# A change to a kernel

A Trainium2 kernel in raw Bass. Each change is traced through the code before it is run; then its result is given, and at the end why.

## The inputs

From the reference program:

~~~python
kernel_name = 'mk_decoder_preln_d4_seqx_r8_3357f6'
~~~

The reference program's inputs, by name, type and shape:

~~~text
x: float32 [8, 128, 128]
ctx_1024: float32 [8, 128, 128]
mask_BxSxS2_bf0: bool [8, 128, 128]
L0_attn_Wq: float32 [128, 1024]
L0_attn_Wkv: float32 [128, 64]
L0_attn_null_kv: float32 [64]
L0_attn_Wout: float32 [1024, 128]
L0_xattn_Wk: float32 [128, 128]
L0_xattn_bk: float32 [128]
L0_xattn_Wq: float32 [128, 128]
L0_xattn_bq: float32 [128]
L0_xattn_Wv: float32 [128, 128]
L0_xattn_bv: float32 [128]
L0_xattn_W1: float32 [128, 512]
L0_xattn_b1: float32 [512]
L0_xattn_W2: float32 [512, 128]
L0_xattn_b2: float32 [128]
L0_ffn_w_gate: float32 [512, 128]
L0_ffn_w_up: float32 [512, 128]
L0_ffn_w_down: float32 [128, 512]
L1_attn_in_proj_w: float32 [644, 128]
L1_attn_conv_w: float32 [384, 4]
L1_attn_conv_b: float32 [384]
L1_attn_init_states: float32 [4, 64, 64]
L1_attn_dt_bias: float32 [4]
L1_attn_A_log: float32 [4]
L1_attn_D: float32 [4]
L1_attn_norm_w: float32 [256]
L1_attn_out_proj_w: float32 [128, 256]
L1_xattn_wq_w: float32 [128, 128]
L1_xattn_wq_b: float32 [128]
L1_xattn_wk_w: float32 [128, 128]
L1_xattn_wk_b: float32 [128]
L1_xattn_wv_w: float32 [128, 128]
L1_xattn_wv_b: float32 [128]
L1_xattn_wo_w: float32 [128, 128]
L1_xattn_wo_b: float32 [128]
L1_ffn_router_scale: float32 [128]
L1_ffn_router_w: float32 [128, 8]
L1_ffn_gating_w: float32 [8, 2, 256, 128]
L1_ffn_linear_w: float32 [8, 256, 128]
L1_ffn_per_expert_scale: float32 [8]
L2_attn_Wq: float32 [128, 768]
L2_attn_Wk: float32 [128, 768]
L2_attn_Wv: float32 [128, 1536]
L2_attn_Wg: float32 [128, 1536]
L2_attn_Wo: float32 [1536, 128]
L2_attn_conv_q: float32 [768, 4]
L2_attn_conv_k: float32 [768, 4]
L2_attn_conv_v: float32 [1536, 4]
L2_attn_Wgk: float32 [128, 12]
L2_attn_Wb: float32 [128, 12]
L2_attn_b_b: float32 [12]
L2_attn_A_log: float32 [12]
L2_attn_dt_bias: float32 [12]
L2_attn_g_norm_weight: float32 [128]
L2_xattn_w_q: float32 [128, 128]
L2_xattn_b_q: float32 [128]
L2_xattn_w_k: float32 [128, 128]
L2_xattn_b_k: float32 [128]
L2_xattn_w_v: float32 [128, 128]
L2_xattn_b_v: float32 [128]
L2_xattn_w_o: float32 [128, 128]
L2_xattn_b_o: float32 [128]
L2_ffn_router_w: float32 [64, 128]
L2_ffn_correction_bias: float32 [64]
L2_ffn_up_w: float32 [64, 128, 64]
L2_ffn_down_w: float32 [64, 64, 128]
L2_ffn_shared_up_w: float32 [128, 256]
L2_ffn_shared_down_w: float32 [256, 128]
L3_attn_w_r: float32 [128, 128]
L3_attn_w_k: float32 [128, 128]
L3_attn_w_v: float32 [128, 128]
L3_attn_w_g: float32 [128, 128]
L3_attn_w_o: float32 [128, 128]
L3_attn_time_maa_k: float32 [128]
L3_attn_time_maa_v: float32 [128]
L3_attn_time_maa_r: float32 [128]
L3_attn_time_maa_g: float32 [128]
L3_attn_time_decay: float32 [16]
L3_attn_time_faaaa: float32 [16]
L3_attn_ln_g: float32 [128]
L3_attn_ln_b: float32 [128]
L3_xattn_Wq: float32 [128, 128]
L3_xattn_Wk: float32 [128, 128]
L3_xattn_Wv: float32 [128, 128]
L3_xattn_Wo: float32 [128, 128]
L3_ffn_W1: float32 [8, 128, 512]
L3_ffn_b1: float32 [8, 512]
L3_ffn_W2: float32 [8, 512, 128]
L3_ffn_b2: float32 [8, 128]
L3_ffn_Wr: float32 [128, 8]
L3_ffn_br: float32 [8]
~~~

## The kernel

This version passes the check below. Parts that the changes do not touch are left out, as marked.

~~~python
import numpy as np
import concourse.bass as bass
from concourse import mybir
F32 = mybir.dt.float32
BF16 = mybir.dt.bfloat16
U8 = mybir.dt.uint8
ALU = mybir.AluOpType
ACT = mybir.ActivationFunctionType
X = mybir.AxisListType.X
B, T, D = 8, 128, 128
H, HD = 16, 8
TOK = B * T
HALF = 512
# ... lines 14 to 34 left out
class Stage:
# ... lines 36 to 43 left out
    def sb(self, name, shape, dtype=F32):
        return self.nc.alloc_sbuf_tensor(f"{self.name}_{name}", shape, dtype)
    def sem(self, name):
        return self.nc.alloc_semaphore(f"{self.name}_{name}")
class Pack:
    def __init__(self, tile, places, loaded):
        self.tile, self.places, self.loaded = tile, places, loaded
    def __getitem__(self, name):
        at, rows, cols = self.places[name]
# ... lines 53 to 55 left out
def bc(ap, axis, n):
    a = ap.unsqueeze(axis)
    shape = list(a.shape)
    shape[axis] = n
    return a.to_broadcast(shape)
def rows_of(ap, n):
    return ap.rearrange("p (a b) -> p a b", a=n)
def layer_norm(nc, g, st, loads, awaited):
    norm = Norm(nc, g, st, name="first_")
# ... lines 65 to 91 left out
def turn_context(nc, g, loads):
    with Stage(nc, "context") as st:
        ctx = st.sb("ctx", [T, B, D])
        loaded, turned = st.sem("loaded"), st.sem("turned")
# ... lines 96 to 132 left out
class Norm:
    def __init__(self, nc, g, st, ahead=False, name="norm_"):
        self.nc, self.g = nc, g
        name = "ahead_" if ahead else name
        (self.var_ready, self.rstd_ready, self.h_ready, self.turned, self.hT_kept) = (
            st.sem(name + s) for s in ("var_ready", "rstd_ready", "h_ready", "turned", "hT_kept"))
        self.stats, self.moments, self.var, self.rstd, self.power = g.norm_scratch
        self.rooted, self.scaled, self.kept = 0, 0, 0
# ... lines 141 to 144 left out
    def take_moments(self, dve, half, eps=1e-5):
# ... lines 146 to 156 left out
    def invert(self, pool, half):
        if half < self.rooted:
            return
        b = slice(4 * half, 4 * half + 4)
        pool.wait_ge(self.var_ready, half + 1 - self.rooted)
        self.nc.gpsimd.tensor_tensor(self.rstd[:, b], self.var[:, b], self.power[:, b], ALU.pow).then_inc(self.rstd_ready, 1)
# ... lines 163 to 171 left out
    def turn(self, pe, half, bank):
        if half < self.kept:
            return
        for j in range(4):
            if half >= self.scaled:
                pe.wait_ge(self.h_ready, 4 * (half - self.scaled) + j + 1)
            last = self.nc.tensor.transpose(bank[:, j * T:(j + 1) * T], self.g.h[:, 4 * half + j, :], self.g.ident)
        last.then_inc(self.turned, 1)
# ... lines 180 to 182 left out
    def keep(self, act, half, bank):
        if half < self.kept:
            return
        self.await_turned(act, half)
        self.nc.scalar.activation(self.g.hT[:, half * HALF:(half + 1) * HALF], bank[:], ACT.Copy).then_inc(self.hT_kept, 1)
# ... lines 188 to 190 left out
def multi_query_attention(nc, g, w, st):
    NH, DH, Q = 16, 64, 4
    UNITS = B * NH // Q
    SCALE = DH ** -0.5
    W = T + 2
    norm, ahead = Norm(nc, g, st), Norm(nc, g, st, ahead=True)
    qT, kvT, kv = st.sb("qT", [128, NH // 2, TOK]), st.sb("kvT", [128, B, W]), st.sb("kv", [T, B, DH])
    causal, null_wide = st.sb("causal", [T, W], BF16), st.sb("null_wide", [128, T])
    top, shift, sums, inv = (st.sb(s, [T, 4, Q]) for s in ("top", "shift", "sums", "inv"))
    p, pT, oT = st.sb("p", [T, 4, Q, W]), st.sb("pT", [T, 3, Q * T]), st.sb("oT", [128, 4, 2 * T])
    (made, kept_act, kept_dve, null_ready, null_done, scored, shifted, exped, inverted, normed, turned, pT_kept_act,
     pT_kept_dve, mixed, oT_kept, projected, added) = (
        st.sem(s) for s in ("made", "kept_act", "kept_dve", "null_ready", "null_done", "scored", "shifted", "exped",
                            "inverted", "normed", "turned", "pT_kept_act", "pT_kept_dve", "mixed", "oT_kept",
                            "projected", "added"))
    bank = g.bank
    tps, oT_bank, out_bank = bank[6], bank[7][:, 0:2 * T], bank[7][:, 2 * T:3 * T]
# ... lines 208 to 213 left out
    def part(i):
# ... lines 215 to 223 left out
        j, half = (Q0.index(i), 0) if i in Q0 else (Q1.index(i), 1)
# ... lines 225 to 230 left out
    with nc.Block() as block:
# ... lines 232 to 252 left out
        def _(pe):
# ... lines 254 to 267 left out
            def scores(s):
# ... lines 269 to 281 left out
                for a in range(2):
                    nc.tensor.matmul(bank[k + a][:, 0:2 * W], g.ident_bf[:], bc(causal[:], 1, 2), start=True, stop=False,
                                     skip_group_check=True)
                for j in range(2):
                    for a in range(2):
                        last = nc.tensor.matmul(bank[k + a][:, j * W:(j + 1) * W],
                                                qT[64 * a:64 * a + 64, 2 * q + j, n * T:(n + 1) * T],
                                                kvT[64 * a:64 * a + 64, n, :], start=False, stop=True,
                                                skip_group_check=True)
                last.then_inc(scored, 1)
            def turn(m):
                pe.wait_ge(normed, m + 1)
                if m >= 1:
                    await_pT(pe, m - 1)
                for i in range(Q):
                    last = nc.tensor.transpose(tps[:, i * T:(i + 1) * T], p[:, m % 4, i, 0:T], g.ident)
                last.then_inc(turned, 1)
            def mix(m):
# ... lines 300 to 308 left out
            def project(h):
                pe.wait_ge(oT_kept, min(2 * h + 3, UNITS))
                if h >= 1:
                    pe.wait_ge(added, h)
                for m in (2 * h, 2 * h + 1):
                    for j in range(2):
                        pair = 2 * (m % 4) + j
                        last = nc.tensor.matmul(out_bank, oT[:, m % 4, j * T:(j + 1) * T],
                                                w["wout"][:, pair * D:(pair + 1) * D],
                                                start=(m % 2 == 0 and j == 0), stop=(m % 2 == 1 and j == 1))
                last.then_inc(projected, 1)
# ... lines 320 to 357 left out
        def _(act):
# ... lines 359 to 364 left out
            def weigh(s):
                act.wait_ge(shifted, s + 1)
                if s >= 4:
                    act.wait_ge(turned, s - 3)
                k = 2 * (s % 3)
                for a in range(2):
                    for j in range(2):
                        i = 2 * a + j
                        last = nc.scalar.activation(p[:, s % 4, i, 0:T + 1], bank[k + a][:, j * W:j * W + T + 1], ACT.Exp,
                                                    bias=shift[:, s % 4, i:i + 1], scale=SCALE,
                                                    accum_out=sums[:, s % 4, i:i + 1])
                last.then_inc(exped, 1)
# ... lines 377 to 401 left out
        def _(dve):
# ... lines 403 to 408 left out
            def keep_values(i, half):
                dve.wait_ge(made, MADE.index(i) + 1)
                nc.vector.tensor_tensor(kv[:, 4 * half:4 * half + 4, :], rows_of(part(i)[:, 0:4 * DH], 4),
                                        bc(w["null_row"][:, 0:DH], 1, 4), ALU.subtract).then_inc(kept_dve, 1)
            def find_shift(s):
                dve.wait_ge(scored, s + 1)
                nc.vector.tensor_reduce(top[:, s % 4, :].rearrange("p (a j) -> p a j", a=2), both_banks(s), X, ALU.max)
                dve.drain()
                nc.vector.tensor_scalar(shift[:, s % 4, :], top[:, s % 4, :], -SCALE, None, ALU.mult).then_inc(shifted, 1)
            def invert(m):
                dve.wait_ge(exped, m + 1)
                nc.vector.reciprocal(inv[:, m % 4, :], sums[:, m % 4, :]).then_inc(inverted, 1)
            def keep_turned(m):
                dve.wait_ge(turned, m + 1)
                if m >= 3:
                    dve.wait_ge(mixed, m - 2)
                nc.vector.tensor_copy(pT[:, m % 3, :], tps[:]).then_inc(pT_kept_dve, 1)
            def keep_mixed(m):
                dve.wait_ge(mixed, m + 1)
                if m >= 4:
                    dve.wait_ge(projected, (m - 4) // 2 + 1)
                nc.vector.tensor_copy(oT[:, m % 4, :], oT_bank).then_inc(oT_kept, 1)
            def add(h):
                dve.wait_ge(projected, h + 1)
                nc.vector.tensor_tensor(g.x[:, h // 2, :], g.x[:, h // 2, :], out_bank, ALU.add).then_inc(added, 1)
# ... lines 434 to 443 left out
            keep_values(VAL0, 0)
# ... lines 445 to 448 left out
            invert(0)
            keep_keys(KV1, 1)
            keep_queries(Q1[1])
            keep_queries(Q1[3])
            invert(1)
            keep_queries(Q1[5])
            keep_queries(Q1[7])
            keep_values(VAL1, 1)
            for s in range(2, UNITS + 6):
                if s % 2 == 1 and 0 <= s - 7:
                    add((s - 7) // 2)
                if s % 2 == 0 and 0 <= s - 3 < UNITS:
                    keep_turned(s - 3)
                if s < UNITS:
                    find_shift(s)
                if 2 <= s - 1 < UNITS:
                    invert(s - 1)
                if 0 <= s - 4 < UNITS:
                    keep_mixed(s - 4)
                if s == 24:
                    dve.drain()
                    ahead.take_moments(dve, 0)
                if s == 29:
                    dve.wait_ge(norm.turned, 2)
# ... lines 473 to 505 stand in the diff
            start_loads(sp, st.loads, [])
        @block.gpsimd
        def _(pool):
            if mask_source is not None:
                pool.wait_ge(g.mask_loaded, 16)
                nc.gpsimd.tensor_scalar(mask_source[0][:], mask_source[1][:], NEG, None, ALU.mult).then_inc(mask_ready, 1)
# ... lines 512 to 537 stand in the diff
                nc.tensor.matmul(k_bank[half][:], w["wk"], half_of(keys_from, half), start=True, stop=True).then_inc(k_made, 1)
            def make_values(half):
                nc.tensor.matmul(v_bank[half][:], g.ident, bc(w["bv"], 1, 4), start=True, stop=False, skip_group_check=True)
                for j in range(4):
                    b = 4 * half + j
                    last = nc.tensor.matmul(v_bank[half][:, j * D:(j + 1) * D], g.ctxT[:, b * T:(b + 1) * T], w["wv"],
                                            start=False, stop=True, skip_group_check=True)
                last.then_inc(v_made, 1)
# ... lines 546 to 610 stand in the diff
            if not keys_here:
                make_keys(0)
            if norm.scaled and not norm.kept:
                norm.turn(pe, 0, hT_bank[0])
            make_values(0)
            if not norm.scaled:
                norm.turn(pe, 0, hT_bank[0])
            if not norm.kept:
                make_queries(0)
# ... lines 620 to 647 stand in the diff
                act.wait_ge(shift_ready, 1)
                act.wait_ge(k_made, 1)
                for r in range(4):
                    nc.scalar.activation(ks[:, r, 0:HALF], k_bank[0][:], ACT.Identity, bias=shift[:, r:r + 1],
                                         scale=g.in_group[:, r:r + 1]).then_inc(k_kept, 1)
            def keep_queries(half):
                act.wait_ge(q_made, half + 1)
                nc.scalar.activation(half_of(qT, half), q_bank[half][:], ACT.Identity, bias=w["bq"]).then_inc(q_kept, 1)
# ... lines 656 to 679 stand in the diff
                keep_keys()
            norm.keep(act, 0, hT_bank[0])
            if not norm.kept:
                keep_queries(0)
            if keys_here:
                keep_keys()
            keep_values(0)
            norm.keep(act, 1, hT_bank[1])
# ... lines 688 to 749 stand in the diff
        g.norm_scaled, g.norm_kept = 1, 1
    return oT, ks
def cross_attention(nc, g, w, st):
    small_head_attention(nc, g, w, st, HD ** -0.5, g.ctxT, out_weight=w["wo"])
def masked_cross_attention(nc, g, w, st):
    mask = st.sb("mask", [T, B, T], BF16)
    small_head_attention(nc, g, w, st, HD ** -0.5, g.ctxT, lambda n: mask[:, n, :], (mask, g.mask8), out_weight=w["wo"])
def attention_with_mlp(nc, g, w, st):
    NJ = 4
    bank = g.bank
    oT, hid = small_head_attention(nc, g, w, st, 1.0, g.hT, lambda n: g.shifted_bf[:, 0, :])
    up, kept, down = st.sem("up"), st.sem("kept"), st.sem("down")
    ahead = Norm(nc, g, st, ahead=True)
    ternary = TernaryWeights(nc, g, st)
    with nc.Block() as block:
        @block.gpsimd
        def _(pool):
            ahead.invert(pool, 0)
        @block.tensor
        def _(pe):
            for m in range(2 * NJ):
                j, half = m % NJ, m // NJ
# ... lines 772 to 775 left out
                nc.tensor.matmul(bank[m % 6][:], w["w1"][:, j * 128:(j + 1) * 128],
                                 oT[:, half * HALF:(half + 1) * HALF], start=True, stop=True).then_inc(up, 1)
# ... lines 778 to 789 left out
        def _(act):
            for m in range(2 * NJ):
                j, half = m % NJ, m // NJ
                act.wait_ge(up, m + 1)
                nc.scalar.activation(hid[:, j, half * HALF:(half + 1) * HALF], bank[m % 6][:], ACT.Gelu,
                                     bias=w["b1"][:, j:j + 1]).then_inc(kept, 1)
        @block.vector
        def _(dve):
            def add(half):
                b = slice(4 * half, 4 * half + 4)
                dve.wait_ge(down, half + 1)
                nc.vector.tensor_tensor(g.x[:, b, :], g.x[:, b, :], rows_of(bank[6 + half][:], 4), ALU.add)
# ... lines 802 to 825 left out
        self.nc.tensor.matmul(bank[:, 0:3], self.g.const["ones"], self.rowsum[:], start=True, stop=True).then_inc(self.means, 1)
# ... lines 827 to 839 left out
class SoftmaxRouter:
    E = 8
    def __init__(self, nc, g, w, st):
        self.nc, self.g, self.w = nc, g, w
        E = self.E
        self.combine = st.sb("combine", [T, B, E])
        self.logit, self.best, self.keep = st.sb("logit", [T, B, E]), st.sb("best", [T, B, 8]), st.sb("keep", [T, B, E])
        self.total, self.combT = st.sb("total", [T, B]), st.sb("combT", [E, TOK])
        self.made, self.centered, self.exped, self.routed, self.combine_turned, self.combT_kept, self.biases = (
            st.sem(s) for s in ("made", "centered", "exped", "routed", "combine_turned", "combT_kept", "biases"))
# ... lines 850 to 876 left out
        for half in range(2):
# ... lines 878 to 880 left out
    def vector(self, dve):
        nc, g, w, E = self.nc, self.g, self.w, self.E
        logit, best, keep, total = self.logit, self.best, self.keep, self.total
# ... lines 884 to 903 left out
        for half in range(2):
            b = slice(4 * half, 4 * half + 4)
            self.nc.vector.tensor_tensor(self.g.x[:, b, :], self.g.x[:, b, :], rows_of(self.g.bank[6 + half][:], 4), ALU.add)
class RenormedRouter:
    E = 8
    def __init__(self, nc, g, w, st):
        self.nc, self.g, self.w = nc, g, w
        E = self.E
# ... lines 912 to 914 left out
        self.logit, self.best, self.keep = st.sb("logit", [T, B, E]), st.sb("best", [T, B, 8]), st.sb("keep", [T, B, E])
        self.total, self.fix = st.sb("total", [T, B]), st.sb("fix", [T, B])
        self.power_set, self.squared, self.rms_ready, self.router_ready, self.made, self.centered, self.exped = (
            st.sem(s) for s in ("power_set", "squared", "rms_ready", "router_ready", "made", "centered", "exped"))
# ... lines 919 to 945 left out
    def vector(self, dve):
        nc, g, w, E = self.nc, self.g, self.w, self.E
        logit, best, keep, total, fix = self.logit, self.best, self.keep, self.total, self.fix
# ... lines 949 to 973 left out
class GroupedRouter:
    E, G, SCALE = 64, 8, 2.5
    def __init__(self, nc, g, w, st):
        self.nc, self.g, self.w = nc, g, w
        E, G = self.E, self.G
        self.combine = st.sb("combine", [T, B, E])
        self.score, self.biased, self.chosen, self.rest = (st.sb(s, [T, B, E]) for s in ("score", "biased", "chosen", "rest"))
# ... lines 981 to 986 left out
    def groups(self, t, half):
# ... lines 988 to 1001 left out
    def score_groups(self, dve, half):
        nc, G = self.nc, self.G
        score, biased, chosen, rest = (self.of(t, half) for t in (self.score, self.biased, self.chosen, self.rest))
# ... lines 1005 to 1020 left out
        nc, G = self.nc, self.G
# ... lines 1022 to 1037 left out
    def choose_experts(self, dve, half):
        nc = self.nc
        biased, rest, best = (self.of(t, half) for t in (self.biased, self.rest, self.best))
# ... lines 1041 to 1046 left out
    def weigh_experts(self, dve, half):
        nc = self.nc
        score, chosen, rest, combine = (self.of(t, half) for t in (self.score, self.chosen, self.rest, self.combine))
# ... lines 1050 to 1063 left out
def many_experts(nc, g, w, st):
    SHARED, TILES, AHEAD, BATCH, RING = 2, 32, 20, 4, 3
    PER_HALF = SHARED + TILES
    UNITS = 2 * PER_HALF
    norm, route = Norm(nc, g, st), GroupedRouter(nc, g, w, st)
    bank = g.bank
# ... lines 1070 to 1075 left out
        st.sem(s) for s in ("hidden", "relued", "squared", "weighed", "summed", "y_kept", "y_turned", "share_turned",
                            "share_kept", "share_written"))
# ... lines 1078 to 1080 left out
        half, j = k // PER_HALF, k % PER_HALF
        return half, j < SHARED, (TILES + j if j < SHARED else j - SHARED)
    def weighed_before(k):
        half, j = k // PER_HALF, k % PER_HALF
        return TILES * half + max(j - SHARED, 0)
    with nc.Block() as block:
# ... lines 1087 to 1196 left out
        def _(dve):
            def weigh(k):
                m = weighed_before(k)
                batch, j = m // BATCH, m % BATCH
                dve.wait_ge(squared, k + 1)
                if j == 0:
                    dve.wait_ge(share_loaded[batch % RING], 32 * (batch // RING + 1))
                nc.vector.tensor_tensor(a[:, k % AHEAD, :], a[:, k % AHEAD, :], share[:, batch % RING, j, :],
                                        ALU.mult).then_inc(weighed, 1)
# ... lines 1206 to 1232 left out
def gated_experts(nc, g, w, st):
    E, TILES = 8, 2
    norm, route = Norm(nc, g, st), RenormedRouter(nc, g, w, st)
    bank = g.bank
    act_out, aT = st.sb("act_out", [128, 2, TILES, HALF]), st.sb("aT", [128, 2, TILES, HALF])
    hidden, activated, gated, summed, added = (st.sem(s) for s in ("hidden", "activated", "gated", "summed", "added"))
# ... lines 1239 to 1242 left out
    with nc.Block() as block:
# ... lines 1244 to 1299 left out
        def _(dve):
# ... lines 1301 to 1309 left out
            def weigh(m):
                half, ex, u = unit(m)
                dve.wait_ge(summed, m + 1)
                dve.drain()
                for b in range(4):
                    seq = 4 * half + b
                    last = nc.vector.scalar_tensor_tensor(g.x[:, seq, :], out[u][:, b * D:(b + 1) * D],
                                                          route.combine[:, seq, ex:ex + 1], g.x[:, seq, :],
                                                          ALU.mult, ALU.add)
                last.then_inc(added, 1)
# ... lines 1320 to 1330 left out
def wide_experts(nc, g, w, st):
    E, TILES = 8, 4
    norm, route = Norm(nc, g, st), SoftmaxRouter(nc, g, w, st)
    bank = g.bank
    rows, shift = st.sb("rows", [E * TILES, 128]), st.sb("shift", [128, E * TILES])
    aT = st.sb("aT", [128, 2, TILES, HALF])
    rows_loaded, rows_turned, shift_kept, hidden, activated, summed, added = (
        st.sem(s) for s in ("rows_loaded", "rows_turned", "shift_kept", "hidden", "activated", "summed", "added"))
# ... lines 1339 to 1411 left out
            def weigh(m):
                half, ex, u = unit(m)
                dve.wait_ge(summed, m + 1)
                dve.drain()
                for b in range(4):
                    seq = 4 * half + b
                    last = nc.vector.scalar_tensor_tensor(g.x[:, seq, :], out[u][:, b * D:(b + 1) * D],
                                                          route.combine[:, seq, ex:ex + 1], g.x[:, seq, :],
                                                          ALU.mult, ALU.add)
                last.then_inc(added, 1)
# ... lines 1422 to 1431 left out
def ternary_ffn(nc, g, w, st):
    INNER, PAIRS = HALF, B // 2
    bank, wq, unit = g.bank, g.ternary_wq, g.ternary_unit
    norm, ahead = Norm(nc, g, st), Norm(nc, g, st, ahead=True)
    peak, inv = st.sb("peak", [T, B]), st.sb("inv", [T, B])
# ... lines 1437 to 1442 left out
    quantised, h_turned, hqT_kept, hidden, silu_ready, prod_ready, inverted, scaled, rounded, prod_turned, prodT_kept, made, added = (
        st.sem(s) for s in ("quantised", "h_turned", "hqT_kept", "hidden", "silu_ready", "prod_ready", "inverted", "scaled",
                            "rounded", "prod_turned", "prodT_kept", "made", "added"))
    gate, up, tps, out = bank[0:2], bank[2:4], g.bank_bf[4:6], bank[6:8]
# ... lines 1447 to 1483 left out
            def project(q):
                for u in range(2):
                    pe.wait_ge(prodT_kept, 2 * q + u + 1)
                    if q >= 1:
                        pe.wait_ge(added, 2 * q + u - 1)
                    for j in range(4):
                        last = nc.tensor.matmul(out[u][:, 0:D], prodT[:, u, j, :], wq[:, 2, j * D:(j + 1) * D],
                                                start=(j == 0), stop=(j == 3))
                    last.then_inc(made, 1)
# ... lines 1493 to 1575 left out
            def add(q):
                for n in (2 * q, 2 * q + 1):
                    dve.wait_ge(made, n + 1)
                    nc.vector.scalar_tensor_tensor(g.x[:, n, :], out[n % 2][:, 0:D], out_scale[:, n:n + 1], g.x[:, n, :],
                                                   ALU.mult, ALU.add).then_inc(added, 1)
# ... lines 1581 to 1602 left out
def time_mix(nc, g, w, st):
    bank = g.bank
    QUARTERS, PAIR, GROUP = B // 2, 2 * T, 4
    norm, ahead = Norm(nc, g, st), Norm(nc, g, st, ahead=True)
# ... lines 1607 to 1609 left out
    kT, gateT = st.sb("kT", [D, TOK]), st.sb("gateT", [D, TOK])
    rs, values = st.sb("rs", [D, GROUP, TOK]), st.sb("values", [T, B, H, 4 * HD])
    slots = values[:].rearrange("p b (j s) (t d) -> p b j (s t) d", s=4, d=HD)[:, :, :, 0::5, :]
# ... lines 1613 to 1625 left out
     var_ready, rstd_ready, rstd_turned, rstdT_kept, spread, scaled, gated, made, added) = (st.sem(x) for x in names)
    R, K, V, G = range(4)
    turn_bank, r_bank, k_bank, v_bank, g_bank = bank[0:2], (bank[2], bank[7]), (bank[3], bank[6]), (bank[4], bank[7]), bank[6:8]
    score, y_bank, c_bank, small_bank, last_bank = bank[0:4], bank[4], bank[5], bank[6], (bank[7], *bank[0:3])
# ... lines 1630 to 1688 left out
            def scores(n, tiles):
                if n % 4 == 0:
                    pe.wait_ge(r_kept, n // 4 + 1)
                    pe.wait_ge(k_kept, n // 4 + 1)
                for j in tiles:
                    if n >= 1:
                        pe.wait_ge(decayed, GROUP * (n - 1) + j + 1)
                    nc.tensor.matmul(score[j][:], kT[32 * j:32 * j + 32, n * T:(n + 1) * T],
                                     rs[32 * j:32 * j + 32, :, n * T:(n + 1) * T], start=True, stop=True).then_inc(scored, 1)
# ... lines 1698 to 1709 left out
            def center(q):
                if q >= 1:
                    pe.wait_ge(c_kept, q)
                pe.wait_ge(y_kept, q + 1)
                nc.tensor.matmul(c_bank[:, 0:PAIR], centering[:], yT[:, q % 2, :], start=True, stop=True).then_inc(c_made, 1)
# ... lines 1715 to 1736 left out
            def project(q):
                pe.wait_ge(gated, q + 1)
                for i in range(2):
                    last = nc.tensor.matmul(last_bank[q][:, PAIR + i * D:PAIR + (i + 1) * D], z[:, q % 2, i * T:(i + 1) * T], w["w_o"],
                                            start=True, stop=True)
                last.then_inc(made, 1)
# ... lines 1743 to 1811 left out
            def keep_values(half):
                act.wait_ge(cleared, half + 1)
                act.wait_ge(v_made, half + 1)
                nc.scalar.activation(slots[:, 4 * half:4 * half + 4].rearrange("p b j s d -> p (b j) s d"),
                                     v_bank[half][:].rearrange("p (m s d) -> p m s d", s=4, d=HD), ACT.Copy).then_inc(v_kept, 1)
# ... lines 1817 to 1919 left out
            def add(q):
                dve.wait_ge(made, q + 1)
                b = slice(2 * q, 2 * q + 2)
                nc.vector.tensor_tensor(g.x[:, b, :], g.x[:, b, :], rows_of(last_bank[q][:, PAIR:2 * PAIR], 2),
                                        ALU.add).then_inc(added, 1)
# ... lines 1925 to 1971 left out
def state_space(nc, g, w, st):
    norm = Norm(nc, g, st)
    NH, DH, DS, TAPS = 4, 64, 64, 4
    DI = NH * DH
    bank = g.bank
    raw = st.sb("raw", [128, 4, B, T + TAPS - 1])
# ... lines 1978 to 1981 left out
    rows = (128, 128, DS, DS)
    proj, raw_kept, convolved, z_made, z_kept, dt_made, pads_set, abs_ready, e_ready, u_ready, log_ready, rate_ready = (
        st.sem(x) for x in ("proj", "raw_kept", "convolved", "z_made", "z_kept", "dt_made", "pads_set", "abs_ready",
                            "e_ready", "u_ready", "log_ready", "rate_ready"))
# ... lines 1986 to 2084 left out
    staged, exponents, prods, decay_ready, pairs, summed, y_made, rms_ready, y_ready, y_turned, yT_kept, made, added = (
        st.sem(x) for x in ("staged", "exponents", "prods", "decay_ready", "pairs", "summed", "y_made", "rms_ready", "y_ready",
                            "y_turned", "yT_kept", "made", "added"))
    heads = lambda t: t.rearrange("p (h d) -> p h d", h=NH)
    mixed, seg, xps, yps, out = bank[0:2], bank[2:4], bank[4:6], bank[6], bank[7]
# ... lines 2090 to 2211 left out
def delta_rule(nc, g, w, st):
    norm, ahead = Norm(nc, g, st), Norm(nc, g, st, ahead=True)
    NH, DK, DV, TAPS, G, NB = 12, 64, 128, 4, 4, 32
# ... lines 2215 to 2217 left out
    bank, banks = g.bank, g.banks
    TILES = [M for M in range(8 * GROUPS) if M < 8 or M % 8 < 4]
# ... lines 2220 to 2239 left out
    AT, PT, R = (st.sb(x, [T, B, G, T]) for x in ("AT", "PT", "R"))
# ... lines 2241 to 2264 left out
     var_ready, rstd_ready, gated, o_turned, yT_kept, out_made, added) = (st.sem(x) for x in names)
# ... lines 2266 to 2369 left out
                last = nc.gpsimd.tensor_copy(pick[:, i, 2 * i:2 * i + 2], g.const["half"])
# ... lines 2371 to 2399 left out
            def project(M):
                hg, m = M // 8, M % 8
                if M == 0:
                    norm.await_kept(pe, 0)
                if hg == 0:
                    if m >= 3:
                        tile_read(pe, M - 3)
                elif m < 2:
                    pe.wait_ge(p_ready, B * hg)
                else:
                    tile_read(pe, M - 2)
                for half in range(2):
                    if M == 0 and half == 1:
                        norm.await_kept(pe, 1)
                    last = nc.tensor.matmul(bank[pair_at(M) + half], weights_of(M)[0], g.hT[:, half * HALF:(half + 1) * HALF],
                                            start=True, stop=True)
                last.then_inc(proj, 1)
# ... lines 2417 to 3061 left out
    g.banks = nc.alloc_psum_tensor("banks", [128, 8, HALF], F32)
    g.bank = [g.banks[:, n, :] for n in range(8)]
# ... lines 3064 to 3254 left out
~~~

## The check

Each version is built for the chip and then run in the instruction-level simulator with its race detector on. The run must end, and the outputs must be finite and agree with the reference within bounds. A version can fail by a data race, a semaphore race, a deadlock, NaN or inf, wrong values, a read of memory that it has not written, or a refusal by the build. The simulator fills memory that was never written with NaN and refuses most reads of bytes that still belong to an earlier tile.

## Change 1, to the kernel above

~~~diff
--- before.py
+++ after.py
@@ -473,33 +473,35 @@
                     ahead.scale(dve, 0)
     g.norm_scaled, g.norm_kept = 1, 1
 def small_head_attention(nc, g, w, st, scale, keys_from, mask=None, mask_source=None, out_weight=None):
-    PAIRS = 2 * B
+    LAST = B + 3
+    G = 4
     carries = out_weight is not None
     norm = Norm(nc, g, st)
     ahead = Norm(nc, g, st, ahead=True) if carries else None
     ks, values = st.sb("ks", [128, 4, TOK]), st.sb("values", [T, B, H, 4 * HD])
-    shift, kT = st.sb("shift", [128, 4]), st.sb("kT", [128, HALF])
-    slots = values[:].rearrange("p b (j s) (t d) -> p b j (s t) d", s=4, d=HD)[:, :, :, 0::5, :]
+    shift, kT, minus = st.sb("shift", [128, 4]), st.sb("kT", [128, HALF]), st.sb("minus", [128, 4, T])
+    slots = values[:].rearrange("p b (j s) (t d) -> p (b j) (s t) d", s=2, d=HD)[:, :, 0::5, :]
+    counters = values[:].rearrange("p b (j s) d -> p (b j) (s d)", s=2)[:, :, 2 * HD::4 * HD + 1]
     qT, oT = st.sb("qT", [128, TOK]), st.sb("oT", [128, TOK])
-    top = st.sb("top", [T, 4, 4])
-    p, pT = st.sb("p", [T, 4, HALF]), st.sb("pT", [T, 2, 4, HALF])
-    raw, inv, inv_wide = st.sb("raw", [128, 2, 2, T]), st.sb("inv", [T, 2, H]), st.sb("inv_wide", [T, 2, H, HD])
-    (cleared, shift_ready, mask_ready, q_made, q_kept, k_made, k_kept, k_kept_too, kT_kept, v_made, v_kept, biased, scored,
-     centered, exped, turned, pT_kept, mixed, raw_kept, sums_turned, inverted, widened, spread, normed, projected, added) = (
-        st.sem(s) for s in ("cleared", "shift_ready", "mask_ready", "q_made", "q_kept", "k_made", "k_kept", "k_kept_too",
-                            "kT_kept", "v_made", "v_kept", "biased", "scored", "centered", "exped", "turned", "pT_kept",
-                            "mixed", "raw_kept", "sums_turned", "inverted", "widened", "spread", "normed", "projected",
-                            "added"))
+    top, topT = st.sb("top", [T, 128]), st.sb("topT", [128, T])
+    pT, raw = st.sb("pT", [T, 2, H, T]), st.sb("raw", [128, 2, T])
+    inv, o = st.sb("inv", [T, H // 2, 2]), st.sb("o", [T, H // 2, 2, HD])
+    (cleared, shift_ready, minus_ready, mask_ready, q_made, q_kept, k_made, k_kept, k_kept_too,
+     kT_kept, v_made, v_kept, biased, scored, topped, top_turned, topT_kept, flipped, exped, mixed, raw_kept, turned,
+     normed, o_turned, oT_kept, projected, added) = (
+        st.sem(s) for s in ("cleared", "shift_ready", "minus_ready", "mask_ready", "q_made",
+                            "q_kept", "k_made", "k_kept", "k_kept_too", "kT_kept", "v_made", "v_kept", "biased", "scored",
+                            "topped", "top_turned", "topT_kept", "flipped", "exped", "mixed", "raw_kept", "turned",
+                            "normed", "o_turned", "oT_kept", "projected", "added"))
     bank = g.bank
-    score, tps, mix = bank[0:4], bank[4:6], bank[6:8]
+    score, flip = bank[0:4], bank[4:8]
+    mix, o_bank, top_bank = bank[0], bank[1][:, 0:T], bank[3][:, 0:T]
+    turned_bank, out_bank = bank[4], bank[5][:, 0:D]
     hT_bank, q_bank, k_bank, v_bank = (bank[0], bank[4]), (bank[2], bank[5]), (bank[1], bank[6]), (bank[3], bank[7])
     keys_here = keys_from is g.hT
     last_bias = "bo" in w.places and out_weight is not None
     def half_of(t, half):
         return t[:, half * HALF:(half + 1) * HALF]
-    def mix_part(n, part):
-        return mix[n % 2][:, part * T:(part + 1) * T]
-    VALUES, SUMS, TURNED, SPREAD, PROJECTED = 0, 1, 2, 3, 0
     with nc.Block() as block:
         @block.sync
         def _(sp):
@@ -512,26 +514,25 @@
             pool.wait_ge(w.loaded, 16)
             nc.gpsimd.tensor_tensor(shift[:], g.in_group[:], w["bk"].to_broadcast([128, 4]), ALU.mult).then_inc(shift_ready, 1)
             for b in range(4):
-                last = nc.gpsimd.memset(values[:, b, :, :], 0.0)
-            last.then_inc(cleared, 1)
+                nc.gpsimd.memset(values[:, b, :, :], 0.0)
+            nc.gpsimd.memset(top[:], 0.0)
+            nc.gpsimd.tensor_scalar(minus[:], bc(g.in_group[:], 2, T), -1.0, None, ALU.mult).then_inc(minus_ready, 1)
+            pool.drain()
+            nc.gpsimd.memset(counters[:, 0:16, :], 1.0).then_inc(cleared, 1)
             norm.invert(pool, 0)
             norm.invert(pool, 1)
-            pool.wait_ge(norm.h_ready, 4 * (2 - norm.scaled))
             for b in range(4, B):
-                last = nc.gpsimd.memset(values[:, b, :, :], 0.0)
-            last.then_inc(cleared, 1)
+                nc.gpsimd.memset(values[:, b, :, :], 0.0)
+            pool.drain()
+            nc.gpsimd.memset(counters[:, 16:32, :], 1.0).then_inc(cleared, 1)
             pool.wait_ge(kT_kept, 1)
             nc.gpsimd.tensor_tensor(ks[:, :, HALF:TOK], bc(kT[:], 1, 4), bc(g.in_group[:], 2, HALF),
                                     ALU.mult).then_inc(k_kept_too, 1)
             if last_bias:
+                pool.wait_ge(norm.h_ready, 4 * (2 - norm.scaled))
                 nc.gpsimd.tensor_tensor(g.x[:], g.x[:], bc(w["bo"], 1, B), ALU.add).then_inc(biased, 1)
-            for n in range(B):
-                pool.wait_ge(inverted, n + 1)
-                if n >= 2:
-                    pool.wait_ge(spread, n - 1)
-                nc.gpsimd.tensor_copy(inv_wide[:, n % 2], bc(inv[:, n % 2, :], 2, HD)).then_inc(widened, 1)
-                if carries and n == 5:
-                    ahead.invert(pool, 0)
+            if carries:
+                ahead.invert(pool, 0)
         @block.tensor
         def _(pe):
             def make_keys(half):
@@ -546,65 +547,88 @@
             def make_queries(half):
                 norm.await_kept(pe, half)
                 nc.tensor.matmul(q_bank[half][:], w["wq"], half_of(g.hT, half), start=True, stop=True).then_inc(q_made, 1)
-            def scores(P):
-                n, pair = P // 2, P % 2
-                if P == 0:
+            def scores(n):
+                if n == 0:
                     pe.wait_ge(q_kept, 1)
                     pe.wait_ge(k_kept, 4)
-                if P == 1:
                     pe.wait_ge(v_kept, 1)
-                if n >= 1:
-                    pe.wait_ge(centered, 2 * (P - 2) + 2)
-                if P == 8:
+                if n == 4:
                     pe.wait_ge(q_kept, 2)
                     pe.wait_ge(k_kept_too, 1)
-                groups = (2 * pair, 2 * pair + 1)
+                if n >= 1:
+                    pe.wait_ge(topT_kept, n)
+                if n >= 3:
+                    pe.wait_ge(raw_kept, n - 2)
+                if n >= 4:
+                    pe.wait_ge(oT_kept, n - 3)
                 if mask is not None:
-                    if P == 0 and mask_source is not None:
+                    if n == 0 and mask_source is not None:
                         pe.wait_ge(mask_ready, 1)
-                    for i in groups:
+                    for i in range(G):
                         nc.tensor.matmul(score[i][:], g.ident_bf[:], bc(mask(n), 1, 4), start=True, stop=False)
-                for i in groups:
-                    last = nc.tensor.matmul(score[i][:], qT[32 * i:32 * i + 32, n * T:(n + 1) * T],
-                                            ks[32 * i:32 * i + 32, :, n * T:(n + 1) * T], start=mask is None, stop=True)
-                    last.then_inc(scored, 1)
-            def turn(P):
-                if P == 0:
-                    pe.wait_ge(q_kept, 2)
-                for e in range(2):
-                    m = 2 * P + e
-                    pe.wait_ge(exped, m + 1)
-                    if m >= 2:
-                        pe.wait_ge(pT_kept, m - 1)
-                    for s in range(4):
-                        last = nc.tensor.transpose(tps[e][:, s * T:(s + 1) * T], p[:, m % 4, s * T:(s + 1) * T], g.ident)
-                    last.then_inc(turned, 1)
+                for i in range(G):
+                    rows = slice(32 * i, 32 * i + 32)
+                    nc.tensor.matmul(score[i][:], qT[rows, n * T:(n + 1) * T], ks[rows, :, n * T:(n + 1) * T],
+                                     start=mask is None, stop=True).then_inc(scored, 1)
+            def flip_scores(n):
+                pe.wait_ge(topT_kept, n + 1)
+                if n == 0:
+                    pe.wait_ge(v_kept, 2)
+                    pe.wait_ge(minus_ready, 1)
+                if n >= 1:
+                    pe.wait_ge(exped, G * n)
+                if n >= 2:
+                    pe.wait_ge(normed, n - 1)
+                if n >= 3 and out_weight is not None:
+                    pe.wait_ge(added, n - 2)
+                if mask is not None:
+                    for i in range(G):
+                        nc.tensor.matmul(flip[i][:], mask(n), bc(g.ident_bf[:], 1, 4), start=True, stop=False,
+                                         skip_group_check=True)
+                for r in range(4):
+                    for i in range(G):
+                        rows = slice(32 * i, 32 * i + 32)
+                        nc.tensor.matmul(flip[i][:, r * T:(r + 1) * T], ks[rows, r, n * T:(n + 1) * T],
+                                         qT[rows, n * T:(n + 1) * T], start=(mask is None and r == 0), stop=False,
+                                         skip_group_check=True)
+                for r in range(4):
+                    for i in range(G):
+                        rows = slice(32 * i, 32 * i + 32)
+                        last = nc.tensor.matmul(flip[i][:, r * T:(r + 1) * T], minus[rows, r, :], topT[rows, :],
+                                                start=False, stop=True, skip_group_check=True)
+                        if r == 3:
+                            last.then_inc(flipped, 1)
             def mix_values(n):
-                pe.wait_ge(pT_kept, 4 * n + 4)
-                if n == 0:
-                    pe.wait_ge(kT_kept, 1)
-                if n == 1:
-                    pe.wait_ge(v_kept, 2)
-                if n >= 2:
-                    pe.wait_ge(added if out_weight is not None else normed, n - 1)
-                for part, ones in ((VALUES, False), (SUMS, True)):
-                    for s in range(4):
+                pe.wait_ge(exped, G * (n + 1))
+                if n + 2 < B:
+                    pe.wait_ge(topped, G * (n + 2) + 1)
+                for R in range(2):
+                    for s in range(2):
                         for j in range(4):
-                            lhsT = g.ones_slots[:, s, :] if ones else values[:, n, 4 * j + s, :]
-                            last = nc.tensor.matmul(mix[n % 2][32 * j:32 * j + 32, part * T:(part + 1) * T], lhsT,
-                                                    pT[:, n % 2, j, s * T:(s + 1) * T], start=(s == 0), stop=(s == 3))
+                            h = 8 * R + 2 * j + s
+                            last = nc.tensor.matmul(mix[32 * j:32 * j + 32, R * T:(R + 1) * T], values[:, n, h, :],
+                                                    pT[:, n % 2, h, :], start=(s == 0), stop=(s == 1))
                 last.then_inc(mixed, 1)
-            def turn_sums(n):
+            def turn_out(n):
+                pe.wait_ge(normed, n + 1)
+                if n + 3 < B:
+                    pe.wait_ge(topped, G * (n + 3) + 2)
+                nc.tensor.transpose(o_bank, o[:].rearrange("p m s d -> p (m s d)"), g.ident).then_inc(o_turned, 1)
+            def turn_top(n):
+                pe.wait_ge(topped, G * (n + 1))
+                nc.tensor.transpose(top_bank, top[:], g.ident).then_inc(top_turned, 1)
+            def project(n):
+                pe.wait_ge(oT_kept, n + 1)
+                if n + 2 < B:
+                    pe.wait_ge(exped, G * (n + 2) + 2)
+                nc.tensor.matmul(out_bank, oT[:, n * T:(n + 1) * T], out_weight, start=True, stop=True).then_inc(projected, 1)
+            def turn_mixed(n):
                 pe.wait_ge(raw_kept, n + 1)
-                nc.tensor.transpose(mix_part(n, TURNED), raw[:, n % 2, 1, :], g.ident).then_inc(sums_turned, 1)
-            def spread_inverse(n):
-                pe.wait_ge(widened, n + 1)
-                nc.tensor.matmul(mix_part(n, SPREAD), inv_wide[:, n % 2].rearrange("p h d -> p (h d)"), g.ident,
-                                 start=True, stop=True).then_inc(spread, 1)
-            def project(n):
-                pe.wait_ge(normed, n + 1)
-                nc.tensor.matmul(mix_part(n, PROJECTED), oT[:, n * T:(n + 1) * T], out_weight,
-                                 start=True, stop=True).then_inc(projected, 1)
+                if n + 1 < B:
+                    pe.wait_ge(exped, G * (n + 1) + 1)
+                for R in range(2):
+                    last = nc.tensor.transpose(turned_bank[:, R * T:(R + 1) * T], raw[:, R, :], g.ident)
+                last.then_inc(turned, 1)
             pe.wait_ge(w.loaded, 16)
             if norm.kept:
                 make_queries(0)
@@ -620,28 +644,28 @@
             if keys_here:
                 make_keys(0)
             scores(0)
-            scores(1)
             norm.turn(pe, 1, hT_bank[1])
             make_queries(1)
             make_keys(1)
             make_values(1)
-            for P in range(PAIRS + 4):
-                n = P // 2
-                if P % 2 == 0 and 2 <= n <= B + 1:
-                    spread_inverse(n - 2)
-                if P % 2 == 0 and 1 <= n <= B:
-                    mix_values(n - 1)
-                if P % 2 == 1 and n - 2 >= 0 and out_weight is not None:
-                    project(n - 2)
-                if P % 2 == 1 and 1 <= n <= B:
-                    turn_sums(n - 1)
-                if P < PAIRS:
-                    turn(P)
-                if P + 2 < PAIRS:
-                    scores(P + 2)
-                if carries and P == PAIRS:
-                    pe.wait_ge(centered, 2 * (PAIRS - 2) + 2)
-                    ahead.turn(pe, 0, score[0])
+            turn_top(0)
+            for k in range(1, LAST):
+                if k < B:
+                    scores(k)
+                if 0 <= k - 1 < B:
+                    flip_scores(k - 1)
+                if 0 <= k - 2 < B:
+                    mix_values(k - 2)
+                if 0 <= k - 3 < B:
+                    turn_out(k - 3)
+                if k < B:
+                    turn_top(k)
+                if 0 <= k - 3 < B and out_weight is not None:
+                    project(k - 3)
+                if 0 <= k - 2 < B:
+                    turn_mixed(k - 2)
+                if carries and k == B:
+                    ahead.turn(pe, 0, score[2])
         @block.scalar
         def _(act):
             def keep_keys():
@@ -656,24 +680,21 @@
             def keep_values(half):
                 act.wait_ge(cleared, half + 1)
                 act.wait_ge(v_made, half + 1)
-                nc.scalar.activation(slots[:, 4 * half:4 * half + 4].rearrange("p b j s d -> p (b j) s d"),
-                                     v_bank[half][:].rearrange("p (m s d) -> p m s d", s=4, d=HD), ACT.Copy).then_inc(v_kept, 1)
-            def weigh(P):
-                for m in (2 * P, 2 * P + 1):
-                    act.wait_ge(centered, m + 1)
-                    nc.scalar.activation(p[:, m % 4, :], p[:, m % 4, :], ACT.Exp, scale=scale).then_inc(exped, 1)
-            def keep(P):
-                n = P // 2
-                if P % 2 == 0 and n >= 2:
+                nc.scalar.activation(slots[:, 32 * half:32 * half + 32], v_bank[half][:].rearrange("p (m s d) -> p m s d", s=2, d=HD),
+                                     ACT.Copy).then_inc(v_kept, 1)
+            def weigh(n, banks):
+                if n >= 2:
                     act.wait_ge(mixed, n - 1)
-                for e in range(2):
-                    act.wait_ge(turned, 2 * P + e + 1)
-                    nc.scalar.activation(pT[:, n % 2, 2 * (P % 2) + e, :], tps[e][:], ACT.Copy).then_inc(pT_kept, 1)
+                for i in banks:
+                    act.wait_ge(flipped, G * n + i + 1)
+                    nc.scalar.activation(pT[:, n % 2, 4 * i:4 * i + 4, :], rows_of(flip[i][:], 4), ACT.Exp,
+                                         scale=scale).then_inc(exped, 1)
+            def keep_out(n):
+                act.wait_ge(o_turned, n + 1)
+                nc.scalar.activation(oT[:, n * T:(n + 1) * T], o_bank, ACT.Copy).then_inc(oT_kept, 1)
             def keep_raw(n):
                 act.wait_ge(mixed, n + 1)
-                if n >= 2:
-                    act.wait_ge(normed, n - 1)
-                nc.scalar.activation(raw[:, n % 2, :, :], rows_of(mix[n % 2][:, 0:2 * T], 2), ACT.Copy).then_inc(raw_kept, 1)
+                nc.scalar.activation(raw[:], rows_of(mix[:, 0:2 * T], 2), ACT.Copy).then_inc(raw_kept, 1)
             if norm.kept:
                 keep_queries(0)
             if not keys_here:
@@ -688,62 +709,59 @@
             keep_queries(1)
             act.wait_ge(k_made, 2)
             nc.scalar.activation(kT[:], k_bank[1][:], ACT.Identity, bias=w["bk"]).then_inc(kT_kept, 1)
-            for P in range(PAIRS + 1):
-                if P < PAIRS:
-                    weigh(P)
-                if P == 1:
-                    keep_values(1)
-                if P % 2 == 0 and P >= 2:
-                    keep_raw(P // 2 - 1)
-                if P < PAIRS:
-                    keep(P)
-                if carries and P == PAIRS:
-                    ahead.keep(act, 0, score[0])
+            keep_values(1)
+            for k in range(1, LAST):
+                if 0 <= k - 1 < B:
+                    weigh(k - 1, (0, 1))
+                if 0 <= k - 3 < B:
+                    keep_out(k - 3)
+                if 0 <= k - 2 < B:
+                    keep_raw(k - 2)
+                if 0 <= k - 1 < B:
+                    weigh(k - 1, (2, 3))
+                if carries and k == B:
+                    ahead.keep(act, 0, score[2])
         @block.vector
         def _(dve):
-            def center(P):
-                groups = (2 * (P % 2), 2 * (P % 2) + 1)
-                for e, i in enumerate(groups):
-                    dve.wait_ge(scored, 2 * P + e + 1)
-                    nc.vector.tensor_reduce(top[:, i, :], rows_of(score[i][:], 4), X, ALU.max)
+            def find_top(n):
+                if n >= 1:
+                    dve.wait_ge(top_turned, n)
+                for i in range(G):
+                    dve.wait_ge(scored, G * n + i + 1)
+                    nc.vector.tensor_reduce(top[:, 32 * i:32 * i + 32:HD], rows_of(score[i][:], 4), X,
+                                            ALU.max).then_inc(topped, 1)
+            def keep_top(n):
+                dve.wait_ge(top_turned, n + 1)
+                nc.vector.tensor_copy(topT[:], top_bank).then_inc(topT_kept, 1)
+            def normalise(n):
+                dve.wait_ge(turned, n + 1)
+                heads = rows_of(turned_bank[:, 0:2 * T], H // 2)
+                nc.vector.reciprocal(inv[:], heads[:, :, 2 * HD:2 * HD + 2])
                 dve.drain()
-                for e, i in enumerate(groups):
-                    if P >= 2:
-                        dve.wait_ge(turned, 2 * (P - 2) + e + 1)
-                    nc.vector.tensor_tensor(rows_of(p[:, i, :], 4), rows_of(score[i][:], 4), bc(top[:, i, :], 2, T),
-                                            ALU.subtract).then_inc(centered, 1)
-            def invert(n):
-                dve.wait_ge(sums_turned, n + 1)
-                if n >= 2:
-                    dve.wait_ge(widened, n - 1)
-                nc.vector.reciprocal(inv[:, n % 2, :], rows_of(mix_part(n, TURNED), H)[:, :, 0]).then_inc(inverted, 1)
-            def normalise(n):
-                dve.wait_ge(spread, n + 1)
-                nc.vector.tensor_tensor(oT[:, n * T:(n + 1) * T], raw[:, n % 2, 0, :], mix_part(n, SPREAD),
-                                        ALU.mult).then_inc(normed, 1)
+                nc.vector.tensor_tensor(o[:], heads[:, :, 0:2 * HD].rearrange("p m (s d) -> p m s d", s=2),
+                                        bc(inv[:], 3, HD), ALU.mult).then_inc(normed, 1)
             def add(n):
                 if n == 0 and last_bias:
                     dve.wait_ge(biased, 1)
                 dve.wait_ge(projected, n + 1)
-                nc.vector.tensor_tensor(g.x[:, n, :], g.x[:, n, :], mix_part(n, PROJECTED), ALU.add).then_inc(added, 1)
+                nc.vector.tensor_tensor(g.x[:, n, :], g.x[:, n, :], out_bank, ALU.add).then_inc(added, 1)
             norm.take_moments(dve, 0)
             norm.take_moments(dve, 1)
             norm.scale(dve, 0)
             norm.scale(dve, 1)
-            for P in range(PAIRS + 4):
-                n = P // 2
-                if P < PAIRS:
-                    center(P)
-                if P % 2 == 1 and n - 2 >= 0 and out_weight is not None:
-                    add(n - 2)
-                if P % 2 == 1 and 1 <= n <= B:
-                    invert(n - 1)
-                if P % 2 == 0 and 2 <= n <= B + 1:
-                    normalise(n - 2)
-                if carries and P == 11:
+            dve.wait_ge(minus_ready, 1)
+            for k in range(LAST):
+                if k < B:
+                    find_top(k)
+                    keep_top(k)
+                if 0 <= k - 3 < B and out_weight is not None:
+                    add(k - 3)
+                if 0 <= k - 2 < B:
+                    normalise(k - 2)
+                if carries and k == 7:
                     dve.drain()
                     ahead.take_moments(dve, 0)
-                if carries and P == 14:
+                if carries and k == 8:
                     norm.await_turned(dve, 1)
                     ahead.scale(dve, 0)
     if carries:
~~~

### Trace

1. Hunks in order.
 - Setup: drops `p`, `inv_wide` and others; adds `minus`, `topT`, `o`, and `counters` over `values`; `slots` regrouped with `s=2`. `score` is banks 0-3 and `flip` banks 4-7; `mix` is bank 0, `o_bank` 1, `top_bank` 3, `turned_bank` 4, `out_bank` 5.
 - Pool: memsets of `values` and `top`, `minus`, drains, two `counters` memsets; the `h_ready` wait moves to the bias add; `ahead.invert` moves to the end.
 - PE: `scores(n)` over all four groups, `flip_scores`, `mix_values`, `turn_out`, `turn_top`, `project`, `turn_mixed`, new loop.
 - ACT: `keep_values` through the new `slots`; `weigh` by banks, `keep_out`, `keep_raw`.
 - DVE: `find_top`, `keep_top`, `normalise`, `add`, new loop; `ahead` at k == 7 and 8.

2. Setup shapes. `values` is [128, 8, 16, 32]. In `"p b (j s) (t d) -> p (b j) (s t) d"` with s=2 and d=8, j = 8 and t = 4, so (b j) = 64 and (s t) = 8. The step `0::5` picks 0 and 5: an even head lands in columns 0-7, an odd head in 8-15. `slots[:, 32 * half:32 * half + 32]` is four batches of 8 pairs, and 4*512/(2*8) = 128/4 = 32 groups also match `v_bank`. In `counters`, (s d) = 64 and `2 * HD::4 * HD + 1` picks 16 and 49: column 16 of the even head, column 17 of the odd one. Its middle axis is also 64 long, 8 per batch.

3. Pool. The first ones memset is `counters[:, 0:16, :]`, the second `counters[:, 16:32, :]`. At 8 pairs per batch, 0:16 is b = 0, 1 and 16:32 is b = 2, 3. Question: who writes ones for b = 4..7, pairs 32 to 63? The loop `for b in range(4, B)` zeroes them in full. `keep_values(1)` writes `slots[:, 32:64]`, columns 0-15 only. No other printed line writes `values`. Columns 16 and 17 of batches 4-7 therefore stay 0.0. This is followed in step 7.
 The second ones memset touches b = 2, 3 after `cleared` reached 1, so it may run beside ACT's `keep_values(0)`. ACT writes columns 0-15 there and Pool 16 and 17: the bytes are disjoint. The first PE read of `values` follows `v_kept` 2, which follows `cleared` 2. `top` is zeroed ahead of `minus_ready`, and DVE waits for that before its loop.

4. The transposed scores. `score[i]` columns r*T hold head 4i+r; its maximum goes to `top` column 32i+8r by `32 * i:32 * i + 32:HD`. `topT` row 32i+8r then holds it and other rows are zero. `minus[rows, r, :]`, taken as minus the group mask, subtracts exactly that row. The mask matmul gives mask transposed through the identity. Without a mask, `start=(mask is None and r == 0)` clears the bits of the whole bank; r = 1..3 overwrite clear bits and the `minus` matmuls add, which is the PSUM rule of the Trainium skill. Each row tile i writes its own bank, so two row tiles do not meet in one.

5. Score-side banks and buffers, on PE. First trip: `flip_scores(0)` waits for `v_kept` 2, after ACT's reads of banks 4 to 7. Middle, k=4: `scores(4)` waits topT_kept 4, raw_kept 2, oT_kept 1, so banks 3, 0 and 1 are read out. `flip_scores(3)` waits exped 12, normed 2, added 1, covering banks 4 and 5. `mix_values(2)` waits topped 17, the bank 0 read of `find_top(4)`; `turn_out(1)` waits topped 18, bank 1. `turn_mixed(2)` waits exped 13 for bank 4 and `project(1)` exped 14 for bank 5.
 `topT` is rewritten only after `turn_top(k)`, which PE issues behind `flip_scores(k-1)`; matmuls complete in program order per the Trainium skill. `top` is held by `top_turned`. `raw` is rewritten after `mixed`, behind `turn_mixed(n-1)`. `o` is rewritten after `turned`, behind `turn_out(n-1)`. `pT` is held by `mixed`.

6. Last trips, where scores and flips no longer supply waits. Is bank 0 free for `mix_values(6)` at k=8? `turn_mixed(5)` at k=7 waited raw_kept 6. Bank 4 for `turn_mixed(7)` at k=9: `turn_out(6)` just before waits normed 7. Bank 5 for `project(6)`: `turn_out(6)` waits normed 7, and `normalise(6)` stands after `add(5)` in DVE's strict FIFO. Bank 1 without `project`: `turn_out(5)` follows exped 28, incremented by `weigh(6, (2, 3))` behind `keep_out(4)` in ACT's FIFO.
 Deadlock: in a trip, DVE's `find_top(k)` needs `scores(k)`, `turn_top(k)` needs `find_top(k)`, `add(k-3)` needs `project(k-3)`, which needs `keep_out(k-3)` and `weigh(k-1, (0, 1))`; `turn_mixed` needs `keep_raw(k-2)`. Each points to an earlier place in its queue; no cycle. `ahead.turn` uses bank 2 after topped 32, and its batches 0-3 were added by k=7.

7. The missing ones. For n = 4, `mix_values(4)` puts in rows 32j+16 and 32j+17 the product of stationary columns 16 and 17 with `pT`. Both columns are zero for every key in both terms s = 0, 1, and `pT` is finite, so both rows are exactly 0.0. `keep_raw(4)` and `turn_mixed(4)` carry them to `heads[:, :, 2 * HD:2 * HD + 2]`. `nc.vector.reciprocal(inv[:], ...)` takes 1/0 = inf, and `o` becomes value times inf: inf, or NaN at a zero value. This occurs for every head and query of batches 4 to 7. Batches 0 to 3 have proper sums.

8. The one competing suspicion is the Pool and ACT writes in interleaved columns of b = 2, 3; they share no byte, so it does not outrank the zero sum, which is certain on every schedule. Forecast: the run reaches n = 4 and produces inf from the reciprocal, then inf or NaN in `o` and the output.

Verdict before the run: it produces NaN or inf (chance of passing: 3 in 100).

### Result

The version produced NaN or inf.

~~~text
NonfiniteError: L0_xattn_inv has 16384 nonfinite elements, 100%
~~~

## Trying a fix

Steps 3 and 7 found it: `inv` is infinite from batch 4 on. The 16384 elements, 100%, fit one broadcast read `bc(inv[:], 3, HD)`, 128*8*2*8. Both `counters` slices must span four batches, 32 pairs each: 0:32 and 32:64, before their `cleared` increments.

~~~diff
--- before.py
+++ after.py
@@ -519,5 +519,5 @@
             nc.gpsimd.tensor_scalar(minus[:], bc(g.in_group[:], 2, T), -1.0, None, ALU.mult).then_inc(minus_ready, 1)
             pool.drain()
-            nc.gpsimd.memset(counters[:, 0:16, :], 1.0).then_inc(cleared, 1)
+            nc.gpsimd.memset(counters[:, 0:32, :], 1.0).then_inc(cleared, 1)
             norm.invert(pool, 0)
             norm.invert(pool, 1)
@@ -525,5 +525,5 @@
                 nc.gpsimd.memset(values[:, b, :, :], 0.0)
             pool.drain()
-            nc.gpsimd.memset(counters[:, 16:32, :], 1.0).then_inc(cleared, 1)
+            nc.gpsimd.memset(counters[:, 32:64, :], 1.0).then_inc(cleared, 1)
             pool.wait_ge(kT_kept, 1)
             nc.gpsimd.tensor_tensor(ks[:, :, HALF:TOK], bc(kT[:], 1, 4), bc(g.in_group[:], 2, HALF),
~~~

Every head of all eight batches now has its column of ones, written after the drained zero memset of the same batches and before the matching `cleared` count, so each sum is positive and its reciprocal finite. The writes beside `keep_values(0)` in batches 2 and 3 also disappear. No space or semaphore count changes. The remaining risk is a fault in the late trips or the `ahead` norm that the inf hid; steps 5 and 6 make that unlikely. Chance of passing: 87 in 100.

The patched version passed the check.

The pass confirms the cause: with ones for all eight batches no nonfinite value is left. The patch cures the fault and adds no wait; it was not run on a chip. "Both `counters` slices must span four batches" is too strong: 0:16 followed by 16:64 covers the same pairs before the second `cleared`, and `flip_scores(0)` waits for `v_kept` 2 ahead of all `mix_values`. That variant was not run.

## Why change 1 failed

A memset fills only the pairs that its slice names, and with s=2 the merged (b j) axis has 8 pairs per batch: the rule is the code's own index arithmetic. Before the change the ones came from `g.ones_slots`, one operand shared by all batches, so no slice over batches could miss any. A chip would be harmed too: the sums are zero there as well, whatever value its reciprocal returns.

The trace in hindsight. The forecast of inf from the reciprocal was right; the message names `inv` and shows neither `o` nor the output. Step 3 decided it, by recounting 16 pairs as two batches instead of four, and step 7 followed the zeros to the reciprocal. One sum in step 2 is false as written: 4*512/(2*8) is 128, not 32. A `v_bank` half has 512 columns, and 512/(2*8) = 32, so that step's conclusion stands. Step 4 took `minus` as the negated group mask, resting on `g.in_group`, whose filling is left out. The patched version's pass supports the closings of steps 4 to 6 in the simulator, for the branches that the run takes; the printed lines do not show whether it takes those with a mask or without `out_weight`. The interleaved Pool and ACT writes of b = 2, 3 that steps 3 and 8 closed are gone in the patched version, where the ones of those batches are written before `cleared` reaches 1.

To carry over. When a rearranged view merges axes and is filled by slices, multiply out the merged length and check that the slices cover every element that is read as filled, above all where such an element makes a divisor.
